# Two-layer mixture-of-experts transformer with gated linear and softmax attention

A Trainium2 kernel in raw Bass, and a series of changes to it. Each change is traced through the code, then its result is given.

Generators such as `gla1`, `mha1` and `route` record their work as `Op`s with the tokens each waits for, and `order()` distributes the recorded work over the PE, ACT, DVE, Pool and SP queues. Most instructions have a fixed engine, while a `move` out of PSUM may be placed on ACT or on DVE. Ordering across engines comes only from these tokens: `count()` numbers them along each queue against one `done_` semaphore per engine, and each DMA ring slot has a semaphore of its own. Eight PSUM banks are handed out by `take`, and a bank's or buffer's `free` list holds the tokens that its next writer must wait for. Attention runs over 16 blocks of 256 tokens, and the experts' rows are scattered into DRAM by indirect DMAs, and their results gathered back from DRAM by indirect DMAs.

## The inputs

The reference program's inputs, by name, type and shape:

~~~text
L0_attn_x: float32 [16, 256, 128]
L0_attn_Wq: float32 [128, 512]
L0_attn_Wk: float32 [128, 512]
L0_attn_Wv: float32 [128, 128]
L0_attn_Wg: float32 [128, 128]
L0_attn_Wgk1: float32 [128, 16]
L0_attn_Wgk2: float32 [16, 512]
L0_attn_bgk2: float32 [512]
L0_attn_Wo: float32 [128, 128]
L0_attn_gnw: float32 [32]
L0_ffn_Wg: float32 [8, 128]
L0_ffn_W1: float32 [8, 512, 128]
L0_ffn_b1: float32 [8, 512]
L0_ffn_Wo: float32 [128, 256]
L0_ffn_bo: float32 [128]
L1_attn_w_qkv: float32 [128, 384]
L1_attn_w_proj: float32 [128, 128]
L1_ffn_router_w: float32 [16, 128]
L1_ffn_router_bias: float32 [16]
L1_ffn_bank_mag: float32 [16, 128, 256]
L1_ffn_bank_freq: float32 [16, 128, 256]
L1_ffn_bank_phase: float32 [16, 256]
L1_ffn_bank_down: float32 [16, 256, 128]
L1_ffn_norm_w: float32 [128]
~~~

## The kernel

This version passes the check below. Parts that the changes do not touch are left out, as marked.

~~~python
import concourse.bass as bass
from concourse import mybir
from contextlib import ExitStack
F32 = mybir.dt.float32
BF16 = mybir.dt.bfloat16
I32 = mybir.dt.int32
ACT = mybir.ActivationFunctionType
ALU = mybir.AluOpType
AX = mybir.AxisListType.X
BLOCKED = "blocked"
NT = 32
NB = 16
NG = 8
E0, E1 = 8, 16
G0, G1 = 18, 20
TWO_PI = 6.2831845
INV2PI = 0.15915494309189535
MAGIC = 12582912.0
SETS = {"exp_and_others": (ACT.Exp, ACT.Tanh), "natural_log_exp_and_others": (ACT.Exp, ACT.Ln), "silu_and_others": (ACT.Tanh, ACT.Sin)}
TABLED = (ACT.Exp, ACT.Tanh, ACT.Ln, ACT.Sin)
class Tok:
    def __init__(self, sem=None, val=None, at=0.0):
        self.sem, self.val, self.at, self.used, self.queued = sem, val, at, False, False
class Op:
    def __init__(self, e, ws, f, tok, inc, us, more, func, stream, n):
        self.e, self.ws, self.f, self.tok, self.inc, self.us, self.more = e, ws, f, tok, inc, us, more
        self.func, self.stream, self.n, self.below = func, stream, n, 0.0
        self.other = None
class Queues:
    ENG = ("pe", "act", "dve", "pool", "sp")
    def __init__(self, nc, ctx):
        self.sem = {e: ctx.enter_context(nc.semaphore(f"done_{e}")) for e in self.ENG}
        self.ops = []
        self.q = {e: [] for e in self.ENG}
        self.rings = {}
        self.clock = {e: 0.0 for e in self.ENG}
        self.latest, self.stream = 0.0, -1
        self.nc, self.ctx = nc, ctx
    def _flat(self, waits):
        ws = []
        for w in waits:
            ws += w if isinstance(w, (list, tuple)) else [w]
        return ws
    def _add(self, e, ws, f, tok, inc, us, more, func=None):
        begin = max([self.clock[e]] + [w.at + 0.15 for w in ws])
        self.clock[e] = begin + us
        tok.at = begin + us + more
        self.latest = max(self.latest, tok.at)
        self.ops.append(Op(e, ws, f, tok, inc, us, more, func, self.stream, len(self.ops)))
        return tok
    def op(self, e, f, *waits, us=0.2, func=None):
        return self._add(e, self._flat(waits), f, Tok(self.sem[e]), 1, us, 0.1 if e == "pe" else 0.0, func)
    def either(self, e, f, us, e2, f2, us2, *waits):
        t = self.op(e, f, *waits, us=us)
        self.ops[-1].other = (e2, f2, us2)
        return t
    def dma(self, e, f, ring, n, *waits, us=0.6, more=2.0):
        r = self.rings.setdefault(ring, [[], 0])
        if len(r[0]) < n:
            r[0].append([self.ctx.enter_context(self.nc.semaphore(f"dma_{ring}{len(r[0])}")), None])
        slot = r[0][r[1] % n]
        r[1] += 1
        ws = self._flat(([slot[1]] if slot[1] else [],) + waits)
        t = Tok(slot[0], (slot[1].val if slot[1] else 0) + 16)
        slot[1] = t
        return self._add(e, ws, f, t, 16, us, more)
    def order(self):
        of = {id(o.tok): o for o in self.ops}
        before, last = {}, {}
        for o in self.ops:
            before[o.n] = last.get((o.e, o.stream))
            last[o.e, o.stream] = o
        for o in reversed(self.ops):
            o.below += o.us + o.more
            for w in o.ws:
                p = of[id(w)]
                p.below = max(p.below, o.below + 0.15)
            p = before[o.n]
# ... lines 79 to 81 left out
        clock = {e: 0.0 for e in self.ENG}
        table = None
        best = {e: None for e in self.ENG}
        stale = set(self.ENG)
        waiting = {}
        for o in self.ops:
            for w in o.ws:
                waiting.setdefault(id(w), set()).update((o.e, o.other[0]) if o.other else (o.e,))
        look = 200
        slack = 0.2
        while True:
            for e in stale:
                seen, found = set(), None
                for i, o in enumerate(left[e][:look]):
                    if o.stream in seen:
                        continue
                    if not o.other:
                        seen.add(o.stream)
                    if not all(w.queued for w in o.ws):
                        continue
                    at = max([clock[e]] + [w.at + 0.15 for w in o.ws])
                    load = 1.28 if o.func in TABLED and table not in SETS_OF[o.func] else 0.0
                    k = (max(at + load - clock[e] - slack, 0.0), -o.below)
                    if found is None or k < found[0]:
                        found = (k, i, o, at, load)
# ... lines 107 to 113 left out
            if o.other:
                e2, f2, us2 = o.other
                here, there = (e, o.e) if e == e2 else (e, e2)
                us = {o.e: o.us, e2: us2}
                if max(clock[there], at) + us[there] < at + us[here] - 0.05:
# ... lines 119 to 146 left out
    def count(self):
        for e in self.ENG:
            n = 0
            for o in self.q[e]:
                if o.inc == 1 and o.tok.used:
                    n += 1
                    o.tok.val = n
    def tables(self):
        funcs = [(i, o.func) for i, o in enumerate(self.q["act"]) if o.func in TABLED]
        loads, have = {}, None
        for k, (i, f) in enumerate(funcs):
            if have and f in SETS[have]:
                continue
            def serves(name):
                return next((m for m in range(k, len(funcs)) if funcs[m][1] not in SETS[name]), len(funcs))
            have = loads[i] = max(SETS_OF[f], key=serves)
        return loads
# ... lines 164 to 180 left out
SETS_OF = {f: [n for n, fs in SETS.items() if f in fs] for f in TABLED}
class Bank:
    def __init__(self, t):
        self.t, self.held, self._free = t, False, []
    @property
    def free(self):
        return self._free
    @free.setter
    def free(self, toks):
        self._free, self.held = toks, False
class Buf:
    def __init__(self, ap, free=()):
        self.ap, self.free = ap, list(free)
def build(nc, A, out):
    ctx = ExitStack()
    with ctx:
        Q = Queues(nc, ctx)
        op, dma = Q.op, Q.dma
        words = 53200
        arena = ctx.enter_context(nc.sbuf_tensor("arena", [128, words], F32))
        at = [0]
        def sb(n, dt=F32):
            w = n if dt in (F32, I32) else (n + 1) // 2
            o = at[0]
            at[0] += w
            assert at[0] <= words, at[0]
            v = arena[:, o:o + w]
            return v if dt == F32 else v.bitcast(dt)
        banks = [Bank(ctx.enter_context(nc.psum_tensor(f"bank{i}", [128, 512], F32))) for i in range(8)]
        def take(r=None):
            b = min((b for b in banks if not b.held), key=lambda b: max([w.at for w in b.free], default=0.0))
            b.held = True
            return b
        pe_rate = 1200
        def mm(o, l, r, *w, start=True, stop=True):
            us = max(64, r.free_size()) / pe_rate * (4 if r.dtype == F32 else 1)
            return op("pe", lambda e: e.matmul(o, l, r, start=start, stop=stop, skip_group_check=True), *w, us=us)
        def tr(o, i, ident, *w):
            return op("pe", lambda e: e.transpose(o, i, ident), *w, us=0.055)
        def act(o, i, f, *w, scale=1.0, bias=0.0):
            us = 0.08 + i.free_size() * 0.00083
            if not isinstance(bias, float):
                us += 0.09
            if f == ACT.Copy:
                return op("act", lambda e: e.activation(o, i, f, scale=scale), *w, us=us)
            return op("act", lambda e: e.activation(o, i, f, scale=scale, bias=bias), *w, us=us, func=f)
        def cost(eng, a):
            return 0.07 + a.free_size() * (0.00104 if eng == "dve" else 0.002)
        def tt(o, a, b, f, *w, eng="dve"):
            return op(eng, lambda e: e.tensor_tensor(o, a, b, f), *w, us=cost(eng, o))
        def ts(o, a, s1, s2, f1, f2, *w, eng="dve"):
            if s2 is None:
                return op(eng, lambda e: e.tensor_scalar(o, a, s1, None, f1), *w, us=cost(eng, o))
            return op(eng, lambda e: e.tensor_scalar(o, a, s1, s2, f1, f2), *w, us=cost(eng, o))
        def stt(o, a, s, b, f1, f2, *w):
            return op("dve", lambda e: e.scalar_tensor_tensor(o, a, s, b, f1, f2), *w, us=cost("dve", o))
        def cp(o, i, *w, eng="dve"):
            return op(eng, lambda e: e.tensor_copy(o, i), *w, us=cost(eng, o))
        def red(o, i, f, *w, negate=None):
            if negate:
                return op("dve", lambda e: e.tensor_reduce(o, i, AX, f, negate=True), *w, us=cost("dve", i))
            return op("dve", lambda e: e.tensor_reduce(o, i, AX, f), *w, us=cost("dve", i))
        def power(o, i, n, *w):
            return op("pool", lambda e: e.tensor_tensor(o, i, half[:, 0:n], ALU.pow), *w, t_half, us=0.3 + 0.17 * n)
        def recip(o, i, *w):
            return op("dve", lambda e: e.reciprocal(o, i), *w, us=0.1 + 0.007 * i.free_size())
        def fill(o, v, *w):
            return op("pool", lambda e: e.memset(o, v), *w, us=cost("pool", o))
        def move(o, i, *w):
            return Q.either("act", lambda e: e.activation(o, i, ACT.Copy), 0.08 + i.free_size() * 0.00083,
                            "dve", lambda e: e.tensor_copy(o, i), cost("dve", o), *w)
        def bc(ap, axis, shape):
            return ap.unsqueeze(axis).to_broadcast(shape)
        def load(o, i, *w, us=0.6, more=2.5):
            return dma("sp", lambda e: e.dma_start(o, i), "ld", 24, *w, us=us, more=more)
# ... lines 256 to 312 left out
        MF = sb(16384, BF16).rearrange("p (z c) -> p z c", z=2)
        stage1 = [Buf(sb(1024)) for _ in range(2)]
        rsc1 = Buf(arena[:, at[0]:at[0] + 6144])
        DN = sb(4096)
# ... lines 317 to 339 left out
        PT = [Buf(sb(3072)) for _ in range(2)]
# ... lines 341 to 345 left out
        xs = [nc.dram_tensor(f"xs{l}", (G * 512, 128), F32).ap() for l, G in enumerate((G0, G1))]
        ys = [nc.dram_tensor(f"ys{l}", (G * 512, 128), F32).ap() for l, G in enumerate((G0, G1))]
# ... lines 348 to 381 left out
        def weights0():
            tw1.extend((yield from split(W1, A["W1"], stage0, [], 512)))
        zt = [[], []]
        def zeros():
            while len(tw1) < 8:
                yield BLOCKED
            for l, G in enumerate((G0, G1)):
                v = xs[l].rearrange("(p r) d -> p (r d)", p=128)
                n = G * 512
                for o in range(0, n, 1024):
                    m = min(1024, n - o)
                    zt[l].append(dma("sp", lambda e, v=v, o=o, m=m: e.dma_start(v[:, o:o + m], zero[:, 0:m]), "zf", 20, t_zero))
                    yield
# ... lines 395 to 424 left out
        def route(l, E, rs_):
            R = rs_.ap
            free = rs_.free
            o = [0]
            def s(n, dt=F32):
                w = n if dt == F32 else (n + 1) // 2
                v = R[:, o[0]:o[0] + w]
                o[0] += w
                return v if dt == F32 else v.bitcast(dt)
# ... lines 434 to 442 left out
            if l == 0:
                t = cp(L3, pl, t, free)
            else:
                t = tt(L3, pl, bc(rb, 1, sh), ALU.add, t, free, t_rb)
            b.free = [t]
            yield
            cand = s(n).rearrange("p (t e) -> p t e", e=E)
            O = s(2 * n, BF16)
            Oem = O.rearrange("p (e k t) -> p e k t", e=E, k=2)
            tO = []
            for k in range(2):
                t = red(m[k], L3, ALU.max, t)
                t = tt(cand, L3, bc(m[k], 2, sh), ALU.is_equal, t)
                t = tt(cand, cand, bc(rev[E], 1, sh), ALU.mult, t)
                t = red(ix, cand, ALU.max, t)
                t = tt(cand, bc(rev[E], 1, sh), bc(ix, 2, sh), ALU.is_equal, t)
                t2 = cp(Oem[:, :, k, :].rearrange("p e t -> p t e"), cand, t)
                tO.append(t2)
                yield
                if k == 0:
                    if l == 0:
                        cexp = s(n).rearrange("p (t e) -> p t e", e=E)
                        td = tt(cexp, L3, bc(m[0], 2, sh), ALU.subtract, t2)
                        t_e = act(cexp, cexp, ACT.Exp, td)
                    t = stt(L3, cand, -1e30, L3, ALU.mult, ALU.add, t2)
            N = 64 * E
            nh = N // 2
            cu, to, inc = s(N), s(N), s(N)
            t_to = []
            for lhs, tl, dst in ((trib, t_trib, cu), (onesb, t_onb, to)):
                for i in range(2):
                    c = take("B2")
                    t = mm(c.t[:, 0:nh], lhs, O[:, nh * i:nh * i + nh], tO, tl, c.free)
                    t = move(dst[:, nh * i:nh * i + nh], c.t[:, 0:nh], t)
                    c.free = [t]
                    t_to.append(t)
            onesc = s(N)
            t = fill(onesc, 1.0, free)
            yield
            t = op("dve", lambda e: e.tensor_tensor_scan(inc, onesc, to, 0.0, ALU.mult, ALU.add), t, t_to, us=2.2)
            t_ex = tt(inc, inc, to, ALU.subtract, t)
            to3 = to.rearrange("p (e b) -> p e b", e=E)
            ne, nt_, en = s(E), s(E), s(E)
            t = red(ne, to3, ALU.add, t_ex)
            sh2 = [128, E, 64]
            t = tt(to3, bc(ne, 2, sh2), bc(thr, 1, sh2), ALU.is_gt, t)
            t = red(nt_, to3, ALU.add, t)
            t = op("dve", lambda e: e.tensor_tensor_scan(en, onesc[:, 0:E], nt_, 0.0, ALU.mult, ALU.add), t)
# ... lines 491 to 496 left out
            t = tt(inc, inc, cu, ALU.add, t)
            t = tt(inc3, inc3, bc(nt_, 2, sh2), ALU.add, t)
            t = tt(inc, inc, O, ALU.mult, t)
            sl = s(64)
            t = red(sl, inc.rearrange("p (e b) -> p b e", e=E), ALU.add, t)
            t_slot = cp(slot_i[l], sl, t)
            res[l] = t_slot
            yield
            ef, oh = s(80), s(80)
            for j0 in range(0, 80, 40):
                v = cu[:, 0:40 * E].rearrange("p (j e) -> p j e", e=E)
                shj = [128, 40, E]
                t = tt(v, bc(jj[:, j0:j0 + 40], 2, shj), bc(en, 1, shj), ALU.is_ge, t_slot, t_en, t)
                t = red(ef[:, j0:j0 + 40], v, ALU.add, t)
            t = ts(ef, ef, float(E - 1), None, ALU.min, None, t)
# ... lines 512 to 548 left out
        def scatter(l):
            while len(zt[l]) < (G0, G1)[l] // 2:
                yield BLOCKED
            toks = []
            for t_ in range(NT):
                for k in range(2):
                    toks.append(dma("pool", lambda e, t_=t_, k=k: e.indirect_dma_start(
                        xs[l][:, :], bass.IndirectOffsetOnAxis(ap=slot_i[l][:, 32 * k + t_:32 * k + t_ + 1], axis=0),
                        xn[:, t_, :], None), "sc", 16, res[l], t_n[l][t_ // 4], zt[l], us=1.05, more=2.5))
                if t_ % 4 == 3:
                    yield
            scat[l] = toks
# ... lines 561 to 563 left out
        def gla1():
            for b in range(NB):
# ... lines 566 to 572 left out
                G = g1T[i2]
# ... lines 574 to 594 left out
                P, N = bufP[i2], bufN
# ... lines 596 to 619 left out
                v = bufV[i2]
                k = take("A1")
                for u in range(2):
                    t = mm(k.t[:, 256 * u:256 * u + 256], xnT[:, 256 * b + 128 * u:256 * b + 128 * u + 128], Wvg, t_wvg, k.free)
                kv = k.t[:, :].rearrange("p (u z c) -> p u z c", u=2, z=2)
                v3 = v.ap.rearrange("p (u c) -> p u c", u=2)
                t_v = move(v3, kv[:, :, 0, :], t, v.free)
                gr = gring[b // 2 % 2]
                gv = gr.ap.rearrange("p (w u c) -> p w u c", w=2, u=2)[:, b % 2]
                t_g = move(gv, kv[:, :, 1, :], t, t_v, gr.free if b % 2 == 0 else [])
                k.free = [t_g]
                part_of[b] = (t_q, t_k, t_v, t_g)
                n1[0] = b + 1
                yield t
        def gla2():
            t_o = [None, None]
            for b in range(NB):
                while n1[0] <= b or len(zt[1]) < G1 // 2:
                    yield BLOCKED
                i2 = b % 2
                t_q, t_k, t_v, t_g = part_of[b]
                P, qg, ki, v, AT, kT = bufP[i2], bufQ[i2], bufK[i2], bufV[i2], bufAT, bufKT
                q4 = qg.ap.rearrange("p (h c) -> p h c", h=4)
                k4 = ki.ap.rearrange("p (h c) -> p h c", h=4)
                t_kT = []
                for u in range(2):
                    us = slice(128 * u, 128 * u + 128)
                    k = take("A2")
                    for h in range(4):
                        t_tr = tr(k.t[:, 128 * h:128 * h + 128], k4[:, h, us], ident, t_k, t_cst, k.free)
                    t_kT.append(move(kT.ap[:, 512 * u:512 * u + 512], k.t[:, :], t_tr, kT.free))
                    k.free = [t_kT[u]]
                    yield t_tr
                for u in range(2):
                    us = slice(128 * u, 128 * u + 128)
                    k = take("A2")
                    for h in range(4):
                        t = mm(k.t[:, 128 * h:128 * h + 128], k4[:, h, us], q4[:, h, us], t_q, t_k, k.free)
                    t_A = tt(AT.ap[:, 512 * u:512 * u + 512].rearrange("p (h c) -> p h c", h=4),
                             k.t[:, :].rearrange("p (h c) -> p h c", h=4), bc(maskA, 1, [128, 4, 128]), ALU.mult, t, AT.free, t_cst)
                    k.free = [t_A]
                    yield t
                ki.free = [t]
                kx, ky = take("A2"), take("A2")
                for h in range(4):
                    mm(kx.t[:, 32 * h:32 * h + 32], kT.ap[0:64, 128 * h:128 * h + 128], v.ap[0:64, 32 * h:32 * h + 32], t_kT, t_v, kx.free)
                for h in range(4):
                    mm(ky.t[:, 32 * h:32 * h + 32], kT.ap[64:128, 128 * h:128 * h + 128], v.ap[64:128, 32 * h:32 * h + 32], ky.free)
                for h in range(4):
                    t = mm(kx.t[:, 128 + 32 * h:128 + 32 * h + 32], kT.ap[0:64, 512 + 128 * h:512 + 128 * h + 128], v.ap[0:64, 128 + 32 * h:128 + 32 * h + 32])
                kT.free = [t]
                S = bufS
                P4 = P.ap.rearrange("p (h c) -> p h c", h=4)
                t_S = []
                for n in range(3):
                    src = (kx.t[:, 0:128], ky.t[:, 0:128], kx.t[:, 128:256])[n]
                    gl = bc(P4[:, :, 64 * n + 63:64 * n + 64].rearrange("p h o -> p (h o)"), 2, [128, 4, 32])
                    Sn = S.ap[:, 128 * n:128 * n + 128]
                    if n:
# ... lines 679 to 681 left out
                    t = tt(Sn.rearrange("p (h c) -> p h c", h=4), src.rearrange("p (h c) -> p h c", h=4), gl, ALU.mult, t, S.free)
                    t_S.append(t)
                    if n == 1:
                        ky.free = [t]
# ... lines 686 to 689 left out
                for u in range(2):
                    for h in range(4):
                        oc = slice(128 * u + 32 * h, 128 * u + 32 * h + 32)
                        t = mm(k.t[:, oc], AT.ap[:, 512 * u + 128 * h:512 * u + 128 * h + 128], v.ap[:, 128 * u + 32 * h:128 * u + 32 * h + 32],
                               t_A, t_v, k.free, stop=False)
                        for c in range(2):
                            n = 2 * u + c
                            if n:
                                t = mm(k.t[64 * c:64 * c + 64, oc], q4[:, h, 64 * n:64 * n + 64], S.ap[:, 128 * (n - 1) + 32 * h:128 * (n - 1) + 32 * h + 32],
                                       t_S[n - 1], start=False, stop=True)
                AT.free, v.free, S.free, qg.free = [t], [t], [t], [t]
                t_o[b % 2] = move(o_all[:, 2 * b:2 * b + 2, :], k.t[:, 0:256].rearrange("p (u c) -> p u c", u=2), t, *zt)
                k.free = [t_o[b % 2]]
                n2[0] = b + 1
                yield
                if b % 2 == 0:
                    continue
                g = b // 2
                of = o_all[:, 4 * g:4 * g + 4, :].rearrange("p t d -> p (t d)")
                o8 = of.rearrange("p (a c) -> p a c", c=32)
                gr = gring[g % 2]
                s3 = gscr.ap
                ms = ostats[:, 16 * g:16 * g + 16]
                t = act(s3, of, ACT.Square, t_o, gscr.free)
                t = red(ms, s3.rearrange("p (a c) -> p a c", c=32), ALU.add, t)
                t = ts(ms, ms, 1.0 / 32, 1e-5, ALU.mult, ALU.add, t)
                t = power(ms, ms, 16, t)
                te = act(s3, gr.ap, ACT.Tanh, t, t_g, scale=0.5)
                yield
                t = tt(o8, o8, bc(ms, 2, [128, 16, 32]), ALU.mult, t)
                te = stt(s3, s3, 1.0, gr.ap, ALU.add, ALU.mult, te)
                t = tt(of, of, s3, ALU.mult, te, t)
                gscr.free = [t]
                gr.free = [te]
                yield
                k = take("A2")
                for c in range(4):
                    t2 = tr(k.t[:, 128 * c:128 * c + 128], o_all[:, 4 * g + c, :], ident, t, k.free)
                t3 = move(oT.ap, k.t[:, :], t2, oT.free)
                k.free = [t3]
                yield
                k = take("A2")
                for c in range(4):
                    t2 = mm(k.t[:, 128 * c:128 * c + 128], oT.ap[:, 128 * c:128 * c + 128], Wo, t3, t_wos, k.free)
                oT.free = [t2]
                t4 = move(of, k.t[:, :], t2)
                k.free = [t4]
                s_tok[0][g] = t4
                yield
        up_done = [0, 0]
        h_tok = {}
        def rows(l, g, xsb):
            b = xsb[g % 2]
            src = xs[l][512 * g:512 * g + 512, :].rearrange("(j p) d -> p j d", p=128)
            return dma("sp", lambda e: e.dma_start(b.ap.rearrange("p (j d) -> p j d", j=4), src), "xs", 2, scat[l], b.free)
        def turn(l, g, xsb, ld):
            k = take("B2")
            for j in range(4):
                t = tr(k.t[:, 128 * j:128 * j + 128], xsb[g % 2].ap[:, 128 * j:128 * j + 128], ident, ld, k.free)
            xsb[g % 2].free = [t]
            b = xTb[g % 2]
            t = move(b.ap[:, 0, :], k.t[:, :], t, b.free)
            t = tt(b.ap[:, 1, :], k.t[:, :], b.ap[:, 0, :], ALU.subtract, t)
            k.free = [t]
            return t
        def up(l, E, W, g, j, k, *w):
            b = xTb[g % 2]
            c4 = slice(128 * j, 128 * j + 128)
            def f(e):
                v = e.value_load(ei[l][0:1, 4 * g + j:4 * g + j + 1], min_val=0, max_val=E - 1)
                for c in range(4):
                    hi = W[:, 0, bass.DynSlice(v * 512 + 128 * c, 128)]
                    lo = W[:, 1, bass.DynSlice(v * 512 + 128 * c, 128)]
                    o = k.t[:, 128 * c:128 * c + 128]
                    e.matmul(o, hi, b.ap[:, 0, c4], start=True, stop=False, skip_group_check=True)
                    e.matmul(o, hi, b.ap[:, 1, c4], start=False, stop=False, skip_group_check=True)
                    r = e.matmul(o, lo, b.ap[:, 0, c4], start=False, stop=True, skip_group_check=True)
                return r
            return op("pe", f, *w, us=0.9)
        def store(l, g, k, yb, t):
            y = yb[g % 2]
            t = move(y.ap, k.t[:, :], t, y.free)
            k.free = [t]
            dst = ys[l][512 * g:512 * g + 512, :].rearrange("(j p) d -> p j d", p=128)
            t = dma("sp", lambda e: e.dma_start(dst, y.ap.rearrange("p (j d) -> p j d", j=4)), "ys", 8, t)
            y.free = [t]
            return t
        def ffn0_up():
            while 0 not in scat:
                yield BLOCKED
            while len(tw1) < 8:
# ... lines 781 to 836 left out
        def fetch(l, g):
            sc = cbuf[g % 2]
            Y = sc.ap.rearrange("p (k t d) -> p k t d", k=2, t=4)
            got = []
            for t_ in range(4 * g, 4 * g + 4):
                for k in range(2):
                    got.append(dma("pool", lambda e, t_=t_, k=k: e.indirect_dma_start(
                        Y[:, k, t_ % 4, :], None, ys[l][:, :],
                        bass.IndirectOffsetOnAxis(ap=slot_i[l][:, 32 * k + t_:32 * k + t_ + 1], axis=0)),
                        "ga", 16, ydone[l], sc.free, us=1.05, more=2.5))
            got_of[l, g] = got
        def fetches(l):
            while l not in ydone:
                yield BLOCKED
            if l == 0:
                cbuf[0].free = tab[0]
            for g in range(NG):
                while g >= 2 and x_tok[l][g - 2] is None:
                    yield BLOCKED
                fetch(l, g)
                yield
        def comb(l, g):
# ... lines 859 to 861 left out
            Y = sc.ap.rearrange("p (k t d) -> p k t d", k=2, t=4)
# ... lines 863 to 874 left out
            else:
# ... lines 876 to 880 left out
                yield
                t = tt(ya, ya, bc(ms, 2, sh), ALU.mult, t, t1)
                t = tt(ya, ya, bc(nw, 1, sh), ALU.mult, t, t_nw, eng="pool")
            t1 = act(ybf, yaf, ACT.Tanh, t, scale=0.5)
            yield
            t = stt(yaf, ybf, 1.0, yaf, ALU.add, ALU.mult, t1)
            xg = x[:, 4 * g:4 * g + 4, :].rearrange("p t d -> p (t d)")
            while s_tok[l][g] is None:
                yield BLOCKED
            t = stt(yaf, yaf, 0.5, s_all[:, 4 * g:4 * g + 4, :].rearrange("p t d -> p (t d)"), ALU.mult, ALU.mult, t, s_tok[l][g])
            t = tt(xg, xg, yaf, ALU.add, t)
            sc.free = [t]
            x_tok[l][g] = t
            yield
        m1, m2 = [0], [0]
        m_of = {}
        def mha_init():
            l0y = ydone[0]
            for b in (bufQs, bufKs, *bufQK, *bufQ2, *bufVe, *PT, ry, yt, yT):
                b.free = list(l0y)
            t1 = fill(bufQs.ap, 0.0, l0y)
            t2 = fill(bufKs.ap, 1.0, l0y)
            t3 = [fill(b.ap, 1.0, l0y) for b in bufVe]
            return t1, t2, t3
        def mha1():
            while 0 not in ydone:
                yield BLOCKED
            t_qs0, t_ks0, t_ve = mha_init()
            for b in range(NB):
                while t_xT[1][b // 2] is None or m2[0] < b - 1:
                    yield BLOCKED
                QK = bufQK[b % 2]
                V = bufVe[b % 2]
                t6 = []
                for u in range(2):
                    tl = 2 * b + u
                    k = take("A1")
                    t = mm(k.t[:, 0:384], xnT[:, 128 * tl:128 * tl + 128], Wqkv, t_xT[1][b // 2], t_qkv, k.free)
                    pq = k.t[:, 0:128].rearrange("p (h c) -> p h c", h=16)
                    pk = k.t[:, 128:256].rearrange("p (h c) -> p h c", h=16)
                    q = bufQs.ap[:, u, :].rearrange("p (h z c) -> p h z c", h=16, z=4)
                    kk = bufKs.ap[:, u, :].rearrange("p (h y z c) -> p h y z c", h=16, y=2, z=2)
                    sh = [128, 16, 2, 8]
                    t1 = move(q[:, :, 0:2, :], bc(pq, 2, sh), t, bufQs.free, t_qs0)
                    t2 = move(kk[:, :, :, 0, :], bc(pk, 2, sh), t, t1, bufKs.free, t_ks0)
                    t3 = move(V.ap[:, u, :, 0:8], k.t[:, 256:384].rearrange("p (h c) -> p h c", h=16), t, t2, V.free, t_ve)
                    t4 = tt(q[:, :, 2, :], pq, q[:, :, 0, :], ALU.subtract, t1, t3)
                    t5 = tt(kk[:, :, 0, 1, :], pk, kk[:, :, 0, 0, :], ALU.subtract, t2, t3)
                    pv = k.t[:, 256:384].rearrange("p (h c) -> p h c", h=16)
                    t3 = tt(V.ap[:, u, :, 8:16], pv, V.ap[:, u, :, 0:8], ALU.subtract, t3)
                    k.free = [t3]
                    yield
                    k = take("A1")
                    kb = k.t[:, :].bitcast(BF16)
                    for z, src in ((0, bufQs), (1, bufKs)):
                        for g in range(4):
                            t = tr(kb[:, 512 * z + 128 * g:512 * z + 128 * g + 128], src.ap[:, u, 128 * g:128 * g + 128], identb, t4, t5, t_idb, k.free)
                    t6.append(move(QK.ap[:, :, :, 128 * u:128 * u + 128], kb.rearrange("p (z g q) -> p z g q", z=2, g=4), t, QK.free))
                    k.free = [t6[u]]
                    yield
                bufKs.free = [t]
                tm = []
                for u, rnd in ((0, 0), (1, 0), (1, 1)):
                    gs = range(4) if u == 0 else range(2 * rnd, 2 * rnd + 2)
                    w = 128 * (u + 1)
                    for i0 in (0, 2):
                        two = [(i, take("A1")) for i in (i0, i0 + 1)]
                        for n, g in enumerate(gs):
                            for i, k in two:
                                p = slice(32 * i, 32 * i + 24)
                                mm(k.t[:, w * n:w * n + w], QK.ap[p, 0, g, 128 * u:128 * u + 128], QK.ap[p, 1, g, 0:w], t6, k.free,
                                   start=(n == 0), stop=False)
                        for i, k in two:
                            kv = k.t[:, :].rearrange("p (n c) -> p n c", c=w)
                            tp = t = mm(kv[:, :, w - 128:w], identb, bc(negb, 1, [128, len(gs), 128]), t_ngb, start=False)
                            mo = bufQs.ap[:, u, :].rearrange("p (g i c) -> p g i c", g=4, i=4)[:, gs[0]:gs[0] + len(gs), i, 24]
                            t = red(mo, kv, ALU.max, t, negate=True)
                            k.free = [t]
                            tm.append(t)
                        yield tp
                Q2 = bufQ2[b % 2]
                k = take("A1")
                kb = k.t[:, :].bitcast(BF16)
                for u in range(2):
                    for g in range(4):
                        t = tr(kb[:, 256 * g + 128 * u:256 * g + 128 * u + 128], bufQs.ap[:, u, 128 * g:128 * g + 128], identb, tm, k.free)
                t7 = move(Q2.ap, kb.rearrange("p (g q) -> p g q", g=4), t, Q2.free)
                k.free = [t7]
                bufQs.free = [t]
                m_of[b] = (t6, t7, t3)
                m1[0] = b + 1
                yield
        pt_of, pv = {}, [0]
        def mha2():
            sc = 8 ** -0.5
            for b in range(NB):
                while m1[0] <= b:
                    yield BLOCKED
                t6, t7, t_v = m_of[b]
                KT, Q2 = bufQK[b % 2].ap[:, 1], bufQ2[b % 2].ap
                for r in range(2):
                    while pv[0] < 2 * b + r - 1:
                        yield BLOCKED
                    B = PT[r]
                    P = (B.ap[:, 0:2048].rearrange("p (i g q) -> p i g q", g=2, i=4),
                         B.ap[:, 2048:3072].rearrange("p (i g q) -> p i g q", g=2, i=4))
                    te = []
                    for kt in range(2):
                        w = 256 - 128 * kt
                        for i0 in (0, 2):
                            two = [(i, take("A2")) for i in (i0, i0 + 1)]
                            for n in range(2):
                                for i, k in two:
                                    p = slice(32 * i, 32 * i + 25)
                                    mm(k.t[:, w * n:w * n + w], KT[p, 2 * r + n, 128 * kt:128 * kt + 128], Q2[p, 2 * r + n, 128 * kt:256], t6, t7, k.free,
                                       start=(n == 0), stop=False)
                            for i, k in two:
                                kv = k.t[:, 0:2 * w].rearrange("p (n c) -> p n c", c=w)
                                t = mm(kv[:, :, 0:128], identb, bc(negTb, 1, [128, 2, 128]), t_ngTb, start=False)
                                t2 = act(P[kt][:, i], kv, ACT.Exp, t, B.free, scale=sc)
                                k.free = [t2]
                                te.append(t2)
                            yield t
                    if r == 1:
                        bufQK[b % 2].free = [t]
                        bufQ2[b % 2].free = [t]
                    pt_of[b, r] = te
        def mha3():
            while len(tmf) < 8 or t_xT[1][NG - 1] is None:
                yield BLOCKED
            for z in stage1:
                z.free = z.free + tmf
            t4_0 = None
            for b in range(NB):
                V = bufVe[b % 2]
                for r in range(2):
                    while (b, r) not in pt_of:
                        yield BLOCKED
                    t_v = m_of[b][2]
                    te = pt_of[b, r]
                    B = PT[r]
                    P = (B.ap[:, 0:2048], B.ap[:, 2048:3072])
                    lows = (stage1[r], nscr)
                    L = (stage1[r].ap.bitcast(BF16), nscr.ap.bitcast(BF16))
                    H, t_l = [], []
                    for kt in range(2):
                        H.append(P[kt].bitcast(BF16).rearrange("p (n z) -> p n z", z=2)[:, :, 1])
                        n = 1024 >> kt
                        for c in range(2):
                            cs = slice(n * c, n * c + n)
                            t_l.append(tt(L[kt][:, cs], P[kt][:, cs], H[kt][:, cs], ALU.subtract, te[4 * kt:4 * kt + 4], lows[kt].free))
                    yield
                    ko = take("A3")
                    ov = ko.t[:, 0:272].rearrange("p (u h c) -> p u h c", u=2, h=8)
                    for i in range(4):
                        for n in range(2):
                            h, hl = 8 * r + 4 * n + i, 4 * n + i
                            o0, o1 = (2 * i + n) * 256, (2 * i + n) * 128
                            for W, st_, en_ in ((H, True, False), (L, False, True)):
                                mm(ov[:, 0, hl, :], W[0][:, o0:o0 + 128], V.ap[:, 0, h, :], te, t_l, t_v, ko.free, start=st_, stop=en_)
                            for kt, W, o in ((0, H, o0 + 128), (0, L, o0 + 128), (1, H, o1), (1, L, o1)):
                                t = mm(ov[:, 1, hl, :], W[kt][:, o:o + 128], V.ap[:, kt, h, :],
# ... lines 1043 to 1052 left out
                    y4 = yt.ap.rearrange("p (u h c) -> p u h c", u=2, h=16)[:, :, 8 * r:8 * r + 8, :]
                    t1 = recip(r3, ov[:, :, :, 16:17].rearrange("p u h o -> p u (h o)"), t, ry.free if r == 0 else [])
                    t2 = cp(y4, ov[:, :, :, 8:16], t, yt.free if r == 0 else [])
                    t2 = tt(y4, y4, ov[:, :, :, 0:8], ALU.add, t2)
                    ko.free = [t2]
                    t2 = tt(y4, y4, bc(r3, 3, [128, 2, 8, 8]), ALU.mult, t1, t2)
                    yield
                ry.free = [t2]
                m2[0] = b + 1
                k = take("A3")
                for u in range(2):
                    t = tr(k.t[:, 128 * u:128 * u + 128], yt.ap[:, 128 * u:128 * u + 128], ident, t2, k.free)
                yt.free = [t]
                t3 = move(yT.ap, k.t[:, 0:256], t, yT.free)
                k.free = [t3]
                yield
                k = take("A3")
                for u in range(2):
                    t = mm(k.t[:, 128 * u:128 * u + 128], yT.ap[:, 128 * u:128 * u + 128], Wproj, t3, t_proj, k.free)
                yT.free = [t]
                t4 = move(s_all[:, 2 * b:2 * b + 2, :].rearrange("p t d -> p (t d)"), k.t[:, 0:256], t, x_tok[0][b // 2])
                k.free = [t4]
                if b % 2:
                    s_tok[1][b // 2] = [t4_0, t4]
                t4_0 = t4
                yield
        tmf, t_dn = [], []
        def weights1():
            while s_tok[0][NG - 1] is None:
                yield BLOCKED
            for b in stage1:
                b.free = [s_tok[0][NG - 1]]
            tmf.extend((yield from split(MF, A["MF"], stage1, [s_tok[0][NG - 1]])))
            while 1 not in tab or t_w[1] is None:
                yield BLOCKED
            t_dn.append(load(DN, A["DN"], rsc1.free))
        up1 = [0, 0]
        def ffn1_up():
            while 1 not in scat or not t_dn:
                yield BLOCKED
            end0 = [s_tok[0][NG - 1]]
            for b in tb + ub:
                b.free = scat[1] + t_xT[1]
# ... lines 1096 to 1102 left out
            for g in range(G1):
                while up1[1] < g - 1:
                    yield BLOCKED
                T, U, R = tb[g % 2], ub[g % 2], rbuf[g % 2]
# ... lines 1107 to 1124 left out
        def ffn1_mid():
            for g in range(G1):
                while up1[0] <= g:
                    yield BLOCKED
                T, U, R = tb[g % 2].ap, ub[g % 2].ap, rbuf[g % 2].ap
# ... lines 1130 to 1154 left out
                    def down(e, k=k, j=j, g=g):
                        v = e.value_load(ei[1][0:1, 4 * g + j:4 * g + j + 1], min_val=0, max_val=E1 - 1)
                        for c in range(2):
                            h0 = 256 * j + 128 * c
                            m = e.matmul(k.t[:, 128 * j:128 * j + 128], tb[g % 2].ap[:, h0:h0 + 128],
                                         DN[:, bass.DynSlice(v * 256 + 128 * c, 128)], start=(c == 0), stop=(c == 1), skip_group_check=True)
                        return m
# ... lines 1162 to 1168 left out
        def first():
            for g in range(NG):
                yield from norm(0, g, [t_x[g]], [])
            yield from route(0, E0, rsc0)
            yield from scatter(0)
        def mid():
            for g in range(NG):
                while x_tok[0][g] is None:
                    yield BLOCKED
                yield from norm(1, g, [x_tok[0][g]], scat[0] + [s_tok[0][g]])
            rsc1.free = [s_tok[0][NG - 1]]
            late["ph"] = load(phe[0:16, :], A["phase"], cbuf[1].free)
            yield from route(1, E1, rsc1)
            cbuf[1].free = tab[1]
            yield from scatter(1)
        def combs(l, odd):
            for g in range(odd, NG, 2):
                yield from comb(l, g)
        def last():
            od = out.rearrange("(t p) d -> p t d", p=128)
            for g in range(NG):
                while x_tok[1][g] is None:
                    yield BLOCKED
                dma("sp", lambda e, g=g: e.dma_start(od[:, 4 * g:4 * g + 4, :], x[:, 4 * g:4 * g + 4, :]), "out", 8, x_tok[1][g])
# ... lines 1193 to 1214 left out
        def prelude():
            yield
            late["wo0"] = load(Wo0, A["Wo0"])
            late["bo"] = load(bo_b, A["bo"])
            late["qkv"] = load(Wqkv, A["Wqkv"])
            late["proj"] = load(Wproj, A["Wproj"])
            late["rb"] = load(rb, A["rb"])
            late["nw"] = load(nw, A["nw"])
# ... lines 1223 to 1233 left out
        def _(eng):
            Q.write("pe", eng)
        @block.scalar
        def _(eng):
            Q.write("act", eng)
        @block.vector
        def _(eng):
            Q.write("dve", eng)
        @block.gpsimd
        def _(eng):
            Q.write("pool", eng)
        @block.sync
        def _(eng):
            Q.write("sp", eng)
            for t in ends:
                eng.wait_ge(t.sem, t.val)
def _layout(v):
# ... lines 1251 to 1259 left out
    a["gnw"] = c(np.tile(v["L0_attn_gnw"], 4)[:, None])
# ... lines 1261 to 1282 left out
def kernel(**inputs):
# ... lines 1284 to 1289 left out
    for name, a in _layout({k: np.asarray(z) for k, z in inputs.items()}).items():
        arrays[f"in_{name}"] = a
        aps[name] = nc.dram_tensor(f"in_{name}", a.shape, mb.dt.from_np(a.dtype), kind="ExternalInput").ap()
    out = nc.dram_tensor("out_x", (4096, 128), mb.dt.float32, kind="ExternalOutput").ap()
# ... lines 1294 to 1297 left out
~~~

## The check

Each version is built for the chip and then run in the instruction-level simulator with its race detector on. The run must end, and the outputs must be finite and agree with the reference within bounds. A version can fail by a data race (a PSUM bank conflict among them), a semaphore race, a deadlock, NaN or inf, wrong values, a read of memory that it has not written, or a refusal by the build. The simulator fills memory that was never written with NaN and refuses most reads of bytes that still belong to an earlier tile.

## Change 1, to the kernel above

~~~diff
--- before.py
+++ after.py
@@ -88,7 +88,7 @@
             for w in o.ws:
                 waiting.setdefault(id(w), set()).update((o.e, o.other[0]) if o.other else (o.e,))
         look = 200
-        slack = 0.2
+        slack = 0.3
         while True:
             for e in stale:
                 seen, found = set(), None
@@ -922,8 +922,8 @@
                     kk = bufKs.ap[:, u, :].rearrange("p (h y z c) -> p h y z c", h=16, y=2, z=2)
                     sh = [128, 16, 2, 8]
                     t1 = move(q[:, :, 0:2, :], bc(pq, 2, sh), t, bufQs.free, t_qs0)
-                    t2 = move(kk[:, :, :, 0, :], bc(pk, 2, sh), t, t1, bufKs.free, t_ks0)
-                    t3 = move(V.ap[:, u, :, 0:8], k.t[:, 256:384].rearrange("p (h c) -> p h c", h=16), t, t2, V.free, t_ve)
+                    t2 = move(kk[:, :, :, 0, :], bc(pk, 2, sh), t, bufKs.free, t_ks0)
+                    t3 = move(V.ap[:, u, :, 0:8], k.t[:, 256:384].rearrange("p (h c) -> p h c", h=16), t, V.free, t_ve)
                     t4 = tt(q[:, :, 2, :], pq, q[:, :, 0, :], ALU.subtract, t1, t3)
                     t5 = tt(kk[:, :, 0, 1, :], pk, kk[:, :, 0, 0, :], ALU.subtract, t2, t3)
                     pv = k.t[:, 256:384].rearrange("p (h c) -> p h c", h=16)
@@ -935,8 +935,8 @@
                     for z, src in ((0, bufQs), (1, bufKs)):
                         for g in range(4):
                             t = tr(kb[:, 512 * z + 128 * g:512 * z + 128 * g + 128], src.ap[:, u, 128 * g:128 * g + 128], identb, t4, t5, t_idb, k.free)
-                    t6.append(move(QK.ap[:, :, :, 128 * u:128 * u + 128], kb.rearrange("p (z g q) -> p z g q", z=2, g=4), t, QK.free))
-                    k.free = [t6[u]]
+                    t6 = move(QK.ap[:, :, :, 128 * u:128 * u + 128], kb.rearrange("p (z g q) -> p z g q", z=2, g=4), t, QK.free)
+                    k.free = [t6]
                     yield
                 bufKs.free = [t]
                 tm = []
~~~

The change raises slack in order() from 0.2 to 0.3, drops the waits on t1 and t2 between three moves in mha1, and keeps t6 as one token instead of a list. Two things are to be checked: whether the last t6 covers both halves of QK for every matmul that waits on it, and whether k.free = [t3] follows every read of that bank by the three moves.

After the loop over `u`, `t6` names the move for u=1, which writes columns 128:256 of `QK.ap`. The move for u=0 writes columns 0:128, and its token now stands only in its bank's `k.free`; the score matmuls no longer wait for it by name. That half is left to queue positions, but in each pass the three moves come ahead of this place.

They read columns 0:128, 128:256 and 256:384 of one bank. `t4` waits for t1 and t3, `t5` for t2 and t3, and the final `t3` is a later DVE instruction, so `k.free = [t3]` follows all three reads.

Among themselves the moves now wait only for the matmul `t` and their own buffers. `order()` may use ACT or DVE for each, at 0.29 against 0.34 µs for `pk`, and each of the 32 triples waits for one matmul with two queues to fill. A `pk` move on ACT and a `V.ap` move on DVE, for example, then read one bank unordered. The Trainium skill's page "PSUM — Partial Sum Buffer" counts two such reads as a collision.

Verdict: it fails with a data race.

Result: the version failed with a data race.

~~~text
PsumBankConflict: PSUM bank conflict (core 0): DVE READ(bank0) and the earlier Activation READ(bank0) both use PSUM bank 0, partitions 0-31, and nothing orders them: the earlier instruction is Activation instruction #438 and engine DVE is only synchronized with Activation instructions through #436. Two engines may not access one 2048-byte PSUM bank within the same 32-partition quadrant at the same time, reads included and whether or not their bytes overlap (here partitions 0-127 on Activation and 0-127 on DVE): the bank is one single-ported RAM per partition and the hardware does not arbitrate. On trn2 the NEFF runs to completion and NRT reports TRAINIUM_NC_ERROR_TYPE_PSUM_COLLISION (NRT_EXEC_COMPLETED_WITH_ERR, code 1004), a colliding read can return corrupted data and a colliding Activation or DVE write is mostly dropped; measured for every pairing of a PE write, an Activation read or write and a DVE read or write in one block, clean across quadrants and across banks. Order the two with a semaphore wait, or put them on different banks. (neuron-cc's scheduler fences such pairs, in a pass concourse does not run; Tile serializes the accesses to each PSUM bank.)
[cut]
~~~

## Change 2, to the kernel above

This one passes the check and is taken as given; some later changes start from it.

~~~diff
--- before.py
+++ after.py
@@ -88,7 +88,7 @@
             for w in o.ws:
                 waiting.setdefault(id(w), set()).update((o.e, o.other[0]) if o.other else (o.e,))
         look = 200
-        slack = 0.2
+        slack = 0.3
         while True:
             for e in stale:
                 seen, found = set(), None
@@ -1010,7 +1010,6 @@
                 yield BLOCKED
             for z in stage1:
                 z.free = z.free + tmf
-            t4_0 = None
             for b in range(NB):
                 V = bufVe[b % 2]
                 for r in range(2):
@@ -1073,8 +1072,7 @@
                 t4 = move(s_all[:, 2 * b:2 * b + 2, :].rearrange("p t d -> p (t d)"), k.t[:, 0:256], t, x_tok[0][b // 2])
                 k.free = [t4]
                 if b % 2:
-                    s_tok[1][b // 2] = [t4_0, t4]
-                t4_0 = t4
+                    s_tok[1][b // 2] = t4
                 yield
         tmf, t_dn = [], []
         def weights1():
~~~

## Change 3, to the kernel above

~~~diff
--- before.py
+++ after.py
@@ -732,7 +732,7 @@
                 for c in range(4):
                     t2 = mm(k.t[:, 128 * c:128 * c + 128], oT.ap[:, 128 * c:128 * c + 128], Wo, t3, t_wos, k.free)
                 oT.free = [t2]
-                t4 = move(of, k.t[:, :], t2)
+                t4 = act(of, k.t[:, :], ACT.Copy, t2)
                 k.free = [t4]
                 s_tok[0][g] = t4
                 yield
@@ -748,7 +748,7 @@
                 t = tr(k.t[:, 128 * j:128 * j + 128], xsb[g % 2].ap[:, 128 * j:128 * j + 128], ident, ld, k.free)
             xsb[g % 2].free = [t]
             b = xTb[g % 2]
-            t = move(b.ap[:, 0, :], k.t[:, :], t, b.free)
+            t = act(b.ap[:, 0, :], k.t[:, :], ACT.Copy, t, b.free)
             t = tt(b.ap[:, 1, :], k.t[:, :], b.ap[:, 0, :], ALU.subtract, t)
             k.free = [t]
             return t
@@ -768,7 +768,7 @@
             return op("pe", f, *w, us=0.9)
         def store(l, g, k, yb, t):
             y = yb[g % 2]
-            t = move(y.ap, k.t[:, :], t, y.free)
+            t = cp(y.ap, k.t[:, :], t, y.free)
             k.free = [t]
             dst = ys[l][512 * g:512 * g + 512, :].rearrange("(j p) d -> p j d", p=128)
             t = dma("sp", lambda e: e.dma_start(dst, y.ap.rearrange("p (j d) -> p j d", j=4)), "ys", 8, t)
~~~

The change fixes the engine of three PSUM copies that order() placed freely: those in gla2 and turn go to ACT, the one in store to DVE. Two things are to be checked: whether the queues order() builds, with these copies now holding their place in their streams, contain no circular wait, and whether the tokens for o_all, xTb and yb cover the writes their consumers read.

`order()` takes an op only past `if not all(w.queued for w in o.ws):`, so an op is queued after every op it waits for. The fixed copies carry no `other`, so `seen.add(o.stream)` holds later ops of their stream that are fixed on that engine behind them. The earliest recorded op not yet queued is first in its stream, and its tokens were all created before it, so it can always be taken. The queues together follow one sequence in which each wait points backwards, and no circle can form.

In `gla2`, one ACT instruction writes all of `of` after the `Wo` matmuls, which lie behind the transposes that read `o_all`; its token is `s_tok[0][g]`. In `turn`, ACT writes `b.ap[:, 0, :]`, and the DVE subtraction waits for that token, reads the same bank and writes `b.ap[:, 1, :]`. The returned token therefore covers both halves, and the two bank reads are ordered. In `store`, `cp` waits for `y.free`, the DMA waits for `cp`, and `y.free` becomes that DMA's token. Each write is named by the token its reader holds.

Verdict: it passes the check.

Result: the version passed the check.

## Change 4, on top of change 2

~~~diff
--- before.py
+++ after.py
@@ -468,14 +468,13 @@
             N = 64 * E
             nh = N // 2
             cu, to, inc = s(N), s(N), s(N)
-            t_to = []
             for lhs, tl, dst in ((trib, t_trib, cu), (onesb, t_onb, to)):
                 for i in range(2):
                     c = take("B2")
                     t = mm(c.t[:, 0:nh], lhs, O[:, nh * i:nh * i + nh], tO, tl, c.free)
                     t = move(dst[:, nh * i:nh * i + nh], c.t[:, 0:nh], t)
                     c.free = [t]
-                    t_to.append(t)
+            t_to = t
             onesc = s(N)
             t = fill(onesc, 1.0, free)
             yield
@@ -632,7 +631,6 @@
                 n1[0] = b + 1
                 yield t
         def gla2():
-            t_o = [None, None]
             for b in range(NB):
                 while n1[0] <= b or len(zt[1]) < G1 // 2:
                     yield BLOCKED
@@ -641,14 +639,13 @@
                 P, qg, ki, v, AT, kT = bufP[i2], bufQ[i2], bufK[i2], bufV[i2], bufAT, bufKT
                 q4 = qg.ap.rearrange("p (h c) -> p h c", h=4)
                 k4 = ki.ap.rearrange("p (h c) -> p h c", h=4)
-                t_kT = []
                 for u in range(2):
                     us = slice(128 * u, 128 * u + 128)
                     k = take("A2")
                     for h in range(4):
                         t_tr = tr(k.t[:, 128 * h:128 * h + 128], k4[:, h, us], ident, t_k, t_cst, k.free)
-                    t_kT.append(move(kT.ap[:, 512 * u:512 * u + 512], k.t[:, :], t_tr, kT.free))
-                    k.free = [t_kT[u]]
+                    t_kT = move(kT.ap[:, 512 * u:512 * u + 512], k.t[:, :], t_tr, kT.free)
+                    k.free = [t_kT]
                     yield t_tr
                 for u in range(2):
                     us = slice(128 * u, 128 * u + 128)
@@ -698,8 +695,8 @@
                                 t = mm(k.t[64 * c:64 * c + 64, oc], q4[:, h, 64 * n:64 * n + 64], S.ap[:, 128 * (n - 1) + 32 * h:128 * (n - 1) + 32 * h + 32],
                                        t_S[n - 1], start=False, stop=True)
                 AT.free, v.free, S.free, qg.free = [t], [t], [t], [t]
-                t_o[b % 2] = move(o_all[:, 2 * b:2 * b + 2, :], k.t[:, 0:256].rearrange("p (u c) -> p u c", u=2), t, *zt)
-                k.free = [t_o[b % 2]]
+                t_o = move(o_all[:, 2 * b:2 * b + 2, :], k.t[:, 0:256].rearrange("p (u c) -> p u c", u=2), t, *zt)
+                k.free = [t_o]
                 n2[0] = b + 1
                 yield
                 if b % 2 == 0:
~~~

The change replaces three token lists by the last token of each: t_to in route, and t_kT and t_o in gla2. Two things are to be checked: whether the last move's t_to covers all four writes into cu and to before the scan and its successors read them, and whether t_kT and t_o each cover both halves of kT.ap and of the o_all group that is read.

In `route` four moves fill `cu` and `to`, in halves of 256 columns for `E0` = 8. Each waits only for its own matmul. `t_to = t` keeps the fourth token, which belongs to the second half of `to`; the scan reads all 512 columns and waits for `t_to` and for `t`, by then the Pool `fill`.

PE yields a product every 256/1200 = 0.21 µs, while a copy is costed at 0.29 µs on ACT and 0.34 µs on DVE, so one queue alone would fall behind and `order()` can fill both. With the third move on ACT and the fourth on DVE, no wait of the scan reaches the ACT write of the first half of `to`. `cu` loses its cover too, but is read only after the scan, as by the add into `inc`.

`t_kT` and `t_o` likewise leave the u=0 half and the even block unnamed. `gla2` is held until ten layer-1 zeroing DMAs are recorded, which follow the eight `tw1` tokens, while `first` goes to `route(0)` right after its norm groups. The scan's read of `to` is therefore likely to race first.

Verdict: it fails with a data race.

Result: the version failed with a data race.

~~~text
RaceCondition: Single-core race (core 0)
READ(arena) without proper synchronization with prior op WRITE(arena) which is Activation instruction #80, but this READ is only synchronized with Activation instructions through #77.
Prior Instruction I-18876 : ACT Activation wait:S[done_act]>=78 out=[dt.float32@arena_set+46785:[[53200, 128], [1, 256]]] in=[dt.float32@bank7_set:[[512, 128], [1, 256]], 0, 1, 0] func=ActivationFunctionType.Copy  update:S[done_act]++1
[cut]
~~~

## Change 5, on top of change 2

~~~diff
--- before.py
+++ after.py
@@ -468,14 +468,13 @@
             N = 64 * E
             nh = N // 2
             cu, to, inc = s(N), s(N), s(N)
-            t_to = []
             for lhs, tl, dst in ((trib, t_trib, cu), (onesb, t_onb, to)):
                 for i in range(2):
                     c = take("B2")
                     t = mm(c.t[:, 0:nh], lhs, O[:, nh * i:nh * i + nh], tO, tl, c.free)
                     t = move(dst[:, nh * i:nh * i + nh], c.t[:, 0:nh], t)
                     c.free = [t]
-                    t_to.append(t)
+            t_to = t
             onesc = s(N)
             t = fill(onesc, 1.0, free)
             yield
@@ -626,13 +625,12 @@
                 t_v = move(v3, kv[:, :, 0, :], t, v.free)
                 gr = gring[b // 2 % 2]
                 gv = gr.ap.rearrange("p (w u c) -> p w u c", w=2, u=2)[:, b % 2]
-                t_g = move(gv, kv[:, :, 1, :], t, t_v, gr.free if b % 2 == 0 else [])
+                t_g = move(gv, kv[:, :, 1, :], t, gr.free if b % 2 == 0 else [])
                 k.free = [t_g]
                 part_of[b] = (t_q, t_k, t_v, t_g)
                 n1[0] = b + 1
                 yield t
         def gla2():
-            t_o = [None, None]
             for b in range(NB):
                 while n1[0] <= b or len(zt[1]) < G1 // 2:
                     yield BLOCKED
@@ -641,14 +639,13 @@
                 P, qg, ki, v, AT, kT = bufP[i2], bufQ[i2], bufK[i2], bufV[i2], bufAT, bufKT
                 q4 = qg.ap.rearrange("p (h c) -> p h c", h=4)
                 k4 = ki.ap.rearrange("p (h c) -> p h c", h=4)
-                t_kT = []
                 for u in range(2):
                     us = slice(128 * u, 128 * u + 128)
                     k = take("A2")
                     for h in range(4):
                         t_tr = tr(k.t[:, 128 * h:128 * h + 128], k4[:, h, us], ident, t_k, t_cst, k.free)
-                    t_kT.append(move(kT.ap[:, 512 * u:512 * u + 512], k.t[:, :], t_tr, kT.free))
-                    k.free = [t_kT[u]]
+                    t_kT = move(kT.ap[:, 512 * u:512 * u + 512], k.t[:, :], t_tr, kT.free)
+                    k.free = [t_kT]
                     yield t_tr
                 for u in range(2):
                     us = slice(128 * u, 128 * u + 128)
@@ -698,8 +695,8 @@
                                 t = mm(k.t[64 * c:64 * c + 64, oc], q4[:, h, 64 * n:64 * n + 64], S.ap[:, 128 * (n - 1) + 32 * h:128 * (n - 1) + 32 * h + 32],
                                        t_S[n - 1], start=False, stop=True)
                 AT.free, v.free, S.free, qg.free = [t], [t], [t], [t]
-                t_o[b % 2] = move(o_all[:, 2 * b:2 * b + 2, :], k.t[:, 0:256].rearrange("p (u c) -> p u c", u=2), t, *zt)
-                k.free = [t_o[b % 2]]
+                t_o = move(o_all[:, 2 * b:2 * b + 2, :], k.t[:, 0:256].rearrange("p (u c) -> p u c", u=2), t, *zt)
+                k.free = [t_o]
                 n2[0] = b + 1
                 yield
                 if b % 2 == 0:
@@ -911,7 +908,6 @@
                     yield BLOCKED
                 QK = bufQK[b % 2]
                 V = bufVe[b % 2]
-                t6 = []
                 for u in range(2):
                     tl = 2 * b + u
                     k = take("A1")
@@ -922,8 +918,8 @@
                     kk = bufKs.ap[:, u, :].rearrange("p (h y z c) -> p h y z c", h=16, y=2, z=2)
                     sh = [128, 16, 2, 8]
                     t1 = move(q[:, :, 0:2, :], bc(pq, 2, sh), t, bufQs.free, t_qs0)
-                    t2 = move(kk[:, :, :, 0, :], bc(pk, 2, sh), t, t1, bufKs.free, t_ks0)
-                    t3 = move(V.ap[:, u, :, 0:8], k.t[:, 256:384].rearrange("p (h c) -> p h c", h=16), t, t2, V.free, t_ve)
+                    t2 = move(kk[:, :, :, 0, :], bc(pk, 2, sh), t, bufKs.free, t_ks0)
+                    t3 = move(V.ap[:, u, :, 0:8], k.t[:, 256:384].rearrange("p (h c) -> p h c", h=16), t, V.free, t_ve)
                     t4 = tt(q[:, :, 2, :], pq, q[:, :, 0, :], ALU.subtract, t1, t3)
                     t5 = tt(kk[:, :, 0, 1, :], pk, kk[:, :, 0, 0, :], ALU.subtract, t2, t3)
                     pv = k.t[:, 256:384].rearrange("p (h c) -> p h c", h=16)
@@ -935,8 +931,8 @@
                     for z, src in ((0, bufQs), (1, bufKs)):
                         for g in range(4):
                             t = tr(kb[:, 512 * z + 128 * g:512 * z + 128 * g + 128], src.ap[:, u, 128 * g:128 * g + 128], identb, t4, t5, t_idb, k.free)
-                    t6.append(move(QK.ap[:, :, :, 128 * u:128 * u + 128], kb.rearrange("p (z g q) -> p z g q", z=2, g=4), t, QK.free))
-                    k.free = [t6[u]]
+                    t6 = move(QK.ap[:, :, :, 128 * u:128 * u + 128], kb.rearrange("p (z g q) -> p z g q", z=2, g=4), t, QK.free)
+                    k.free = [t6]
                     yield
                 bufKs.free = [t]
                 tm = []
~~~

The change reduces t_to, t_kT, t_o and t6 to the last token of each and drops the waits between neighbouring moves in gla1 and mha1. Two things are to be checked: whether k.free = [t_g] in gla1 implies that the move behind t_v has finished reading the bank, and whether each remaining single token covers every piece of cu, to, kT.ap, o_all and QK.

In `gla1` the move behind `t_v` reads `kv[:, :, 0, :]` and the one behind `t_g` reads `kv[:, :, 1, :]`: 256 elements each, on all 128 partitions of one bank. In the version it starts from, `t_g` waited for `t_v`. Now both wait for the matmul `t`, and otherwise only for `v.free` and, at even b, `gr.free`.

Both can become ready at one matmul, and `order()` may put each on ACT (0.29 µs) or DVE (0.34 µs). With `t_v` on ACT and `t_g` on DVE, both engines read one bank with nothing between them, which the Trainium skill's page "PSUM — Partial Sum Buffer" counts as a collision, reads included. `k.free = [t_g]` does not imply `t_v` either, so the bank's next matmul is not held for the ACT read.

`t_to`, `t_kT`, `t_o` and `t6` each name only the last piece, and the moves in `mha1` lose the same ordering. These are expected later: `gla2` waits for `n1[0]`, `mha1` for `ydone[0]`, and `route(0)` follows all eight norm groups, while block 0 here reads 256 columns of `xnT`.

Verdict: it fails with a data race.

Result: the version failed with a data race.

~~~text
PsumBankConflict: PSUM bank conflict (core 0): DVE READ(bank3) and the earlier Activation READ(bank3) both use PSUM bank 3, partitions 0-31, and nothing orders them: the earlier instruction is Activation instruction #43 and engine DVE is only synchronized with Activation instructions through #41. Two engines may not access one 2048-byte PSUM bank within the same 32-partition quadrant at the same time, reads included and whether or not their bytes overlap (here partitions 0-127 on Activation and 0-127 on DVE): the bank is one single-ported RAM per partition and the hardware does not arbitrate. On trn2 the NEFF runs to completion and NRT reports TRAINIUM_NC_ERROR_TYPE_PSUM_COLLISION (NRT_EXEC_COMPLETED_WITH_ERR, code 1004), a colliding read can return corrupted data and a colliding Activation or DVE write is mostly dropped; measured for every pairing of a PE write, an Activation read or write and a DVE read or write in one block, clean across quadrants and across banks. Order the two with a semaphore wait, or put them on different banks. (neuron-cc's scheduler fences such pairs, in a pass concourse does not run; Tile serializes the accesses to each PSUM bank.)
[cut]
~~~

## Change 6, on top of change 2

~~~diff
--- before.py
+++ after.py
@@ -964,7 +964,7 @@
                 for u in range(2):
                     for g in range(4):
                         t = tr(kb[:, 256 * g + 128 * u:256 * g + 128 * u + 128], bufQs.ap[:, u, 128 * g:128 * g + 128], identb, tm, k.free)
-                t7 = move(Q2.ap, kb.rearrange("p (g q) -> p g q", g=4), t, Q2.free)
+                t7 = act(Q2.ap, kb.rearrange("p (g q) -> p g q", g=4), ACT.Copy, t, Q2.free)
                 k.free = [t7]
                 bufQs.free = [t]
                 m_of[b] = (t6, t7, t3)
@@ -1062,14 +1062,14 @@
                 for u in range(2):
                     t = tr(k.t[:, 128 * u:128 * u + 128], yt.ap[:, 128 * u:128 * u + 128], ident, t2, k.free)
                 yt.free = [t]
-                t3 = move(yT.ap, k.t[:, 0:256], t, yT.free)
+                t3 = act(yT.ap, k.t[:, 0:256], ACT.Copy, t, yT.free)
                 k.free = [t3]
                 yield
                 k = take("A3")
                 for u in range(2):
                     t = mm(k.t[:, 128 * u:128 * u + 128], yT.ap[:, 128 * u:128 * u + 128], Wproj, t3, t_proj, k.free)
                 yT.free = [t]
-                t4 = move(s_all[:, 2 * b:2 * b + 2, :].rearrange("p t d -> p (t d)"), k.t[:, 0:256], t, x_tok[0][b // 2])
+                t4 = act(s_all[:, 2 * b:2 * b + 2, :].rearrange("p t d -> p (t d)"), k.t[:, 0:256], ACT.Copy, t, x_tok[0][b // 2])
                 k.free = [t4]
                 if b % 2:
                     s_tok[1][b // 2] = t4
~~~

The change fixes three copies out of PSUM on ACT, those giving t7 in mha1 and t3 and t4 in mha3, where order() chose between ACT and DVE. Two things are to be checked: whether the t4 in s_tok[1][b // 2] covers both blocks' writes into s_all, and whether the ACT queue, with these copies kept in stream order, contains no circular wait.

Block 2g writes tiles 4g and 4g+1 of `s_all`, block 2g+1 writes 4g+2 and 4g+3, and `comb` reads all four after the odd block's `t4`. Both copies are now plain ACT ops from the one `mha3` generator, without `other`. In `order()`, `seen.add(o.stream)` lets no later ACT op of that stream pass the first, so the even copy stands ahead of the odd one in `q["act"]`. `count()` numbers tokens along that queue, and the Trainium skill's page "TensorE: Matmul & The Clock Gate" calls ACT strict FIFO. The count that a wait on the odd `t4` needs is reached only after the even write, so one token covers both.

The ACT copy for `t7` waits for transposes and `Q2.free`, the one for `t3` for transposes and `yT.free`, and `t4` for the `Wproj` matmuls and `x_tok[0][b // 2]`. All these tokens belong to ops recorded earlier. `order()` queues an op only when every `w.queued` holds, and the earliest unqueued op always meets that and heads its stream. Every wait points backwards in one common sequence, so ACT closes no circle.

Verdict: it passes the check.

Result: the version passed the check.
